# A change to a kernel

A Trainium2 kernel in Tile. Each change is traced through the code before it is run; then its result is given, and at the end why.

## The inputs

The reference program's inputs, by name, type and shape:

~~~text
x: float32 [8, 112, 256]
ctx_512: float32 [8, 375, 128]
L0_attn_Wih_q: float32 [1024, 256]
L0_attn_Whh_q: float32 [1024, 256]
L0_attn_b_q: float32 [1024]
L0_attn_Wih_k: float32 [1024, 256]
L0_attn_Whh_k: float32 [1024, 256]
L0_attn_b_k: float32 [1024]
L0_attn_Wq1: float32 [64, 256]
L0_attn_bq1: float32 [64]
L0_attn_Wq2: float32 [1024, 64]
L0_attn_bq2: float32 [1024]
L0_attn_Wk1: float32 [64, 256]
L0_attn_bk1: float32 [64]
L0_attn_Wk2: float32 [256, 64]
L0_attn_bk2: float32 [256]
L0_attn_Wv: float32 [256, 256]
L0_attn_bv: float32 [256]
L0_attn_Wo: float32 [256, 1024]
L0_xattn_Wq: float32 [256, 256]
L0_xattn_bq: float32 [256]
L0_xattn_Wk: float32 [128, 256]
L0_xattn_bk: float32 [256]
L0_xattn_Wv: float32 [128, 256]
L0_xattn_bv: float32 [256]
L0_ffn_w_gate: int32 [768, 256]
L0_ffn_w_up: int32 [768, 256]
L0_ffn_w_down: int32 [256, 768]
L1_attn_Wq: float32 [256, 256]
L1_attn_bq: float32 [256]
L1_attn_Wk: float32 [256, 256]
L1_attn_bk: float32 [256]
L1_attn_Wv: float32 [256, 256]
L1_attn_bv: float32 [256]
L1_attn_Wo: float32 [256, 256]
L1_attn_bo: float32 [256]
L1_xattn_Wq: float32 [256, 256]
L1_xattn_bq: float32 [256]
L1_xattn_Wk: float32 [128, 256]
L1_xattn_bk: float32 [256]
L1_xattn_Wv: float32 [128, 256]
L1_xattn_bv: float32 [256]
L1_xattn_Wo: float32 [256, 256]
L1_xattn_bo: float32 [256]
L1_ffn_gate_w: float32 [9, 256]
L1_ffn_dyn_gate_w: float32 [8, 128, 256]
L1_ffn_dyn_up_w: float32 [8, 128, 256]
L1_ffn_dyn_down_w: float32 [8, 256, 128]
L1_ffn_sh_gate_w: float32 [1, 512, 256]
L1_ffn_sh_up_w: float32 [1, 512, 256]
L1_ffn_sh_down_w: float32 [1, 256, 512]
L2_attn_Wq: float32 [256, 1024]
L2_attn_Wk: float32 [256, 512]
L2_attn_Wv: float32 [256, 512]
L2_attn_Wo: float32 [1024, 256]
L2_xattn_ln1_g: float32 [256]
L2_xattn_ln1_b: float32 [256]
L2_xattn_ln2_g: float32 [256]
L2_xattn_ln2_b: float32 [256]
L2_xattn_a1_wq: float32 [16, 256, 32]
L2_xattn_a1_wk: float32 [16, 256, 32]
L2_xattn_a1_wv: float32 [16, 256, 32]
L2_xattn_a1_li1_w: float32 [512, 256]
L2_xattn_a1_li1_b: float32 [256]
L2_xattn_a1_lnx_g: float32 [256]
L2_xattn_a1_lnx_b: float32 [256]
L2_xattn_a1_lny_g: float32 [256]
L2_xattn_a1_lny_b: float32 [256]
L2_xattn_a1_ln3_g: float32 [256]
L2_xattn_a1_ln3_b: float32 [256]
L2_xattn_a1_li2_w: float32 [256, 1024]
L2_xattn_a1_li2_b: float32 [1024]
L2_xattn_a1_li3_w: float32 [1024, 256]
L2_xattn_a1_li3_b: float32 [256]
L2_xattn_a2_wq: float32 [16, 256, 32]
L2_xattn_a2_wk: float32 [16, 128, 32]
L2_xattn_a2_wv: float32 [16, 128, 32]
L2_xattn_a2_li1_w: float32 [512, 256]
L2_xattn_a2_li1_b: float32 [256]
L2_xattn_a2_lnx_g: float32 [256]
L2_xattn_a2_lnx_b: float32 [256]
L2_xattn_a2_lny_g: float32 [128]
L2_xattn_a2_lny_b: float32 [128]
L2_xattn_a2_ln3_g: float32 [256]
L2_xattn_a2_ln3_b: float32 [256]
L2_xattn_a2_li2_w: float32 [256, 1024]
L2_xattn_a2_li2_b: float32 [1024]
L2_xattn_a2_li3_w: float32 [1024, 256]
L2_xattn_a2_li3_b: float32 [256]
L2_ffn_w1_w: float32 [1024, 256]
L2_ffn_w1_s: float32 [1024]
L2_ffn_w2_w: float32 [1024, 256]
L2_ffn_w2_s: float32 [1024]
L2_ffn_h1_w: float32 [1024, 1024]
L2_ffn_h1_s: float32 [1024]
L2_ffn_h2_w: float32 [1024, 1024]
L2_ffn_h2_s: float32 [1024]
L2_ffn_w3_w: float32 [256, 1024]
L2_ffn_w3_s: float32 [256]
L3_attn_Wp: float32 [256, 40]
L3_attn_bp: float32 [40]
L3_attn_Wv: float32 [256, 256]
L3_attn_Wo: float32 [256, 256]
L3_xattn_Wq: float32 [256, 256]
L3_xattn_Wkv: float32 [512, 128]
L3_xattn_Wo: float32 [256, 256]
L3_ffn_gate_w: float32 [1024, 256]
L3_ffn_up_w: float32 [1024, 256]
L3_ffn_down_w: float32 [256, 1024]
L3_ffn_s_in: float32 [1]
L3_ffn_s_in_down: float32 [1]
~~~

## The kernel

This version passes the check below. Parts that the changes do not touch are left out, as marked.

~~~python
# ... lines 1 to 4 stand in the diff
from concourse import bass_isa, mybir
from concourse._compat import with_exitstack
F32 = mybir.dt.float32
I32 = mybir.dt.int32
BF16 = mybir.dt.bfloat16
I16 = mybir.dt.int16
AF = mybir.ActivationFunctionType
ALU = mybir.AluOpType
AX = mybir.AxisListType
ET = mybir.EngineType
PSUM = bass.MemoryType.PSUM
P = 128
S, NB, D = 112, 8, 256
T = S * NB
HT = T // 2
HB = NB // 2
CTX, CH, NCH, DC = 375, 125, 3, 128
COLS = 2048
NBUF = 8
NEG = -1.0e30
EPS = 1e-5
TINY = 1.1754944e-38
def _fm(w):
# ... lines 28 to 59 left out
def _weights(inp):
    def g(layer):
        return lambda name: inp[f"{layer}_{name}"]
# ... lines 63 to 163 left out
    for n in ("h1", "h2"):
        for j in range(4):
            blobs.append([(f"l2f_{n}_{j}", _fm(f(f"{n}_w")[256 * j : 256 * j + 256].T))])
    blobs.append([("l2f_w3", _fm(f("w3_w").T))])
    v2 = [(f"l2f_{n}_s", _col(f(f"{n}_s"))) for n in ("w1", "w2", "h1", "h2")]
    for pf in ("a1", "a2"):
        for n in ("lnx_g", "lnx_b", "lny_g", "lny_b", "ln3_g", "ln3_b", "li2_b"):
            v2.append((f"{pf}_{n}", _col(xa(f"{pf}_{n}"))))
# ... lines 172 to 194 left out
    return blobs, ints, raw, v0 + v1 + v2 + v3
# ... lines 196 to 222 left out
def _lay(parts, cols=None):
    at, where = 0, {}
    width = cols or sum(a.shape[1] for _, a in parts)
    out = np.zeros((P, width), np.float32)
    for name, a in parts:
        assert a.dtype == np.float32, name
        out[: a.shape[0], at : at + a.shape[1]] = a
        where[name] = (at, *a.shape)
        at += a.shape[1]
    assert at <= width
    return out, where, at
def _pack(inp):
    blobs, ints, raw, vec = _weights(inp)
    laid = [_lay(b, COLS) for b in blobs]
    where = {n: (i, *w) for i, (_, ws, _) in enumerate(laid) for n, w in ws.items()}
    v, vw, _ = _lay(vec)
    c, cw, _ = _lay(_constants())
    arrays = {
        "in_x": np.ascontiguousarray(inp["x"]),
        "in_ctx": np.ascontiguousarray(inp["ctx_512"].reshape(NB * NCH, CH, DC).swapaxes(0, 1)),
        "in_ctxT": np.ascontiguousarray(inp["ctx_512"].reshape(NB * CTX, DC).T),
        "in_w": np.stack([a for a, _, _ in laid]),
        "in_wint": np.stack(ints),
        "in_wq": np.stack(raw),
        "in_vec": v,
# ... lines 248 to 253 stand in the diff
        self.tiles, self.dead = [], 0
        self.load()
    def load(self):
        while len(self.tiles) < min(len(self.used), self.dead + NBUF):
            i = len(self.tiles)
            t = self.pool.tile([P, COLS], F32, tag="w", name=f"w{i}")
            n = self.used[i]
            self.nc.sync.dma_start(t[:, :n], self.src[i, :, :n])
            self.tiles.append(t)
    def done(self, name):
        self.dead = max(self.dead, self.where[name][0] + 1)
        self.load()
    def __call__(self, name, k=None):
        i, at, rows, cols = self.where[name]
        assert self.dead <= i < len(self.tiles), name
        ap = self.tiles[i][:rows, at : at + cols]
        return ap if k is None else ap.rearrange("p (k n) -> p k n", k=k)
class _Kernel:
    def __init__(self, ctx, tc, args, plan):
        self.tc, self.nc, self.args = tc, tc.nc, args
        nc = self.nc
        where, used, self.vw, self.cw = plan
        pool = ctx.enter_context(tc.tile_pool(name="keep", bufs=1))
        self.small = ctx.enter_context(tc.tile_pool(name="small", bufs=4))
# ... lines 278 to 285 left out
        self.vec = pool.tile([P, nv], F32, tag="vec", name="vec")
        nc.sync.dma_start(self.vec, args["in_vec"])
# ... lines 288 to 290 left out
        self.xn = pool.tile([P, NB, D], F32, tag="xn", name="xn")
        self.xnT = pool.tile([P, 2, T], F32, tag="xnT", name="xnT")
        self.ident = self.c("ident")
    def c(self, name):
        at, rows, cols = self.cw[name]
        return self.cst[:rows, at : at + cols]
    def v(self, name, i=0):
        at, rows, _ = self.vw[name]
        return self.vec[:rows, at + i : at + i + 1]
    def v8(self, name):
        at, rows, _ = self.vw[name]
        return self.vec[:rows, at : at + 8]
    def t(self, pool, shape, tag, dt=F32):
        self.n += 1
        return pool.tile(shape, dt, tag=tag, name=f"{tag}_{self.n}")
    def cp(self, out, in_):
        self.turn ^= 1
        if self.turn:
            self.nc.vector.tensor_copy(out, in_)
        else:
            self.nc.scalar.copy(out, in_)
    def mm(self, out, pairs):
# ... lines 313 to 332 stand in the diff
        st = self.t(small, [P, 24, 6], "st")
        mv = self.t(small, [P, 24, 2], "mv")
# ... lines 335 to 355 stand in the diff
                evac(self.turned(src, ps, kc, half, tag), kc, half)
# ... lines 357 to 363 stand in the diff
        tp = self.t(ps, [P, 512], tag)
        for j in range(HB):
            self.nc.tensor.transpose(
                tp[:, j * S : (j + 1) * S],
                src[:S, half * HB + j, kc * P : (kc + 1) * P],
                self.ident[:S, :S],
            )
        return tp[:, :HT]
    def tokens(self, b, src=None):
        src = self.xnT if src is None else src
        return [src[:, k, b * S : (b + 1) * S] for k in range(src.shape[1])]
    def add_to_x(self, b, ps, row=None):
        nc = self.nc
        if row is not None:
            nc.gpsimd.tensor_tensor(self.x[:S, b, :], self.x[:S, b, :], row[:S, :], ALU.add)
        nc.vector.tensor_tensor(self.x[:S, b, :], ps, self.x[:S, b, :], ALU.add)
    def softmax_rows(self, sc, work, heads, scale, mask=None):
        nc = self.nc
        e = self.t(work, [P, 4, S], "e")[:S, :heads, :]
        mx = self.t(self.small, [P, 4], "mx")[:S, :heads]
        src = sc
        if mask is not None:
# ... lines 386 to 391 left out
    def heads_T(self, e, work, ps, heads, mask=None):
# ... lines 393 to 397 left out
        src = tp[:S, : heads * S].rearrange("p (h s) -> p h s", h=heads)
        if mask is None:
            self.cp(eT, src)
# ... lines 401 to 408 left out
    def out_T(self, o, work, ps, cols):
        n = cols // P
        oT = self.t(work, [P, n, S], "oT")
        for c0 in range(0, n, 4):
# ... lines 413 to 419 left out
            self.cp(oT[:, c0 : c0 + m, :], tp[:, : m * S].rearrange("p (c s) -> p c s", c=m))
# ... lines 421 to 424 left out
        return out
    def self_psum(self, ctx):
        return ctx.enter_context(self.tc.tile_pool(name="ps_self", bufs=2, space=PSUM))
    def l0_attn(self):
        nc, tc, w = self.nc, self.tc, self.w
        with ExitStack() as outer:
            keep = outer.enter_context(tc.tile_pool(name="l0a", bufs=1))
            hs = self.t(keep, [P, 2, 2, NB, S], "hs")
            vv = self.t(keep, [P, NB, 4, 64], "vv")
            with tc.tile_pool(name="ps_l0a", bufs=2, space=PSUM) as ps, tc.tile_pool(name="l0a_x", bufs=1) as px:
                xs = self.t(px, [P, 2, S // 16, NB, 16], "xs")
                self.ln_T_mm(ps, xs)
                self.lstm(hs, xs, ps)
                w.done("l0a_b_k")
                wv = w("l0a_wv", 2)
                bv = w("l0a_bv").rearrange("p (h d) -> p h d", h=4)
                for b in range(NB):
                    pm = self.t(ps, [P, 512], "mm")[:S, :D]
                    self.mm(pm, [(x, wv[:, k, :]) for k, x in enumerate(self.tokens(b))])
                    nc.vector.tensor_tensor(
                        vv[:S, b], pm.rearrange("p (h d) -> p h d", h=4), bv[:S], ALU.add
                    )
# ... lines 447 to 453 stand in the diff
                for j in range(HB):
                    self.nc.tensor.transpose(
                        tp[:, j * S : (j + 1) * S],
                        self.xn[:S, half * HB + j, kc * P : (kc + 1) * P],
                        self.ident[:S, :S],
                    )
                bs = slice(half * HB, (half + 1) * HB)
                self.nc.vector.tensor_copy(
                    xs[:, kc, :, bs, :].rearrange("p m b r -> p b m r"),
                    tp[:, :HT].rearrange("p (b m r) -> p b m r", b=HB, r=16),
                )
                self.nc.scalar.copy(self.xnT[:, kc, half * HT : (half + 1) * HT], tp[:, :HT])
    def lstm(self, hs, xs, ps0):
        nc, tc = self.nc, self.tc
        G = range(4)
        whh = [self.w("l0a_hh_q", 2), self.w("l0a_hh_k", 2)]
        wih = [self.w("l0a_ih_q", 2), self.w("l0a_ih_k", 2)]
        bias = [self.w("l0a_b_q"), self.w("l0a_b_k")]
        pick = self.c("pick").rearrange("p (r m) -> p r m", r=16)
        with tc.tile_pool(name="ps_lstm", bufs=2, space=PSUM) as ps, tc.tile_pool(
            name="lstm", bufs=2
        ) as work, tc.tile_pool(name="lstm_c", bufs=1) as cpool:
            xw = self.t(cpool, [P, 2, S // 16, 1024], "xw")
            cell = [self.t(cpool, [P, 64], f"cell{l}") for l in range(2)]
            def inputs(m, l, half):
                cols = slice(512 * half, 512 * half + 512)
                pm = self.t(ps0, [P, 512], "mm")
                steps = [xs[:, k, m, :, :].rearrange("p b r -> p (b r)") for k in range(2)]
                self.mm(pm, [(x, wih[l][:, k, cols]) for k, x in enumerate(steps)])
# ... lines 483 to 537 left out
    def l0_attend(self, hs, vv):
        nc, tc, w = self.nc, self.tc, self.w
        wo = w("l0a_wo", 8)
        with ExitStack() as ctx:
            acts = ctx.enter_context(tc.tile_pool(name="l0a_q", bufs=1))
# ... lines 543 to 554 left out
            def unit(half, l):
                bs = slice(half * HB, (half + 1) * HB)
# ... lines 557 to 559 left out
                self.mm(pm, [(w1[:, k, :], hs[:, l, k, bs, :].rearrange("p b t -> p (b t)")) for k in range(2)])
                hids[l] = self.t(acts, [P, HT], f"hid{name}")
                nc.scalar.activation(hids[l], pm, AF.Relu, bias=self.v(f"l0a_b{name}1"))
            def pair(half, l, c):
# ... lines 564 to 566 left out
                pms = [self.t(ps, [P, 512], "tr")[:, :HT] for _ in range(2)]
# ... lines 568 to 579 left out
            def score(b, p):
# ... lines 581 to 588 left out
                for i in range(4):
                    for r in range(2):
                        rows = slice(64 * r, 64 * r + 64)
                        nc.tensor.matmul(
                            scs[b, 2 * p + r][:, i, :], qT[rows, 4 * p + i, cols], kT[rows, p, cols],
# ... lines 594 to 608 left out
            def divide(b, g):
                hs4 = slice(4 * g, 4 * g + 4)
                ri = self.t(self.small, [P, 4], "ri4")[:S]
# ... lines 612 to 644 left out
            def prepare(half):
                for l in (0, 1):
                    unit(half, l)
                    yield
                pair(half, 1, 0)
                yield
                for c in range(4):
                    pair(half, 0, c)
                    yield
            with tc.manual_schedule(engines={ET.PE, ET.DVE, ET.Activation}):
                for _ in prepare(0):
                    pass
# ... lines 657 to 659 left out
                for i in range(n + 4):
# ... lines 661 to 679 left out
                    if i < 8:
                        next(later, None)
                    if 2 <= i < n + 2:
                        attend(*slots[i - 2])
    def divided(self, out, av, hd, factor=None):
        nc = self.nc
        n = out.shape[1]
        ri = self.t(self.small, [P, 16], "ri")[:S, :n]
# ... lines 688 to 693 left out
    def l0_xattn(self):
        nc, tc, w = self.nc, self.tc, self.w
        with ExitStack() as ctx:
            acts = ctx.enter_context(tc.tile_pool(name="l0x", bufs=1))
            work = ctx.enter_context(tc.tile_pool(name="l0x_w", bufs=2))
            ps = ctx.enter_context(tc.tile_pool(name="ps_l0x", bufs=2, space=PSUM))
            cx = self.t(acts, [P, NB * NCH, DC], "cx")
            nc.sync.dma_start(cx[:CH], self.args["in_ctx"])
# ... lines 702 to 721 left out
            self.ln_T(ps)
            qT = self.t(acts, [P, T], "qT")
            rows = self.t(acts, [P, NB], "rows")[:S]
            for half in range(2):
                cols = slice(half * HT, (half + 1) * HT)
                pm = self.t(ps, [P, 512], "mm")[:, :HT]
                self.mm(pm, [(m[:, k, :], self.xnT[:, k, cols]) for k in range(2)])
# ... lines 729 to 732 left out
            nc.vector.tensor_scalar(rows, pm, qk, None, ALU.add)
# ... lines 734 to 737 left out
            def exponent(b):
                row = rows[:, b : b + 1]
                nm = self.t(self.small, [P, 1], "nm")[:S]
# ... lines 741 to 743 left out
                sus[b] = self.t(self.small, [P, 1], "su")[:S]
                nc.scalar.activation(es[b], scs.pop(b), AF.Exp, bias=nm, accum_out=sus[b])
            def turn(b):
                e = es.pop(b)
                tp = self.t(ps, [P, 512], "tr")
                for c in range(NCH):
                    nc.tensor.transpose(
                        tp[:CH, c * S : (c + 1) * S], e[:, c * CH : (c + 1) * CH], self.ident[:S, :S]
                    )
                eTs[b] = self.t(work, [P, NCH, S], "xeT")[:CH]
                nc.scalar.copy(eTs[b], tp[:CH, : NCH * S].rearrange("p (c s) -> p c s", c=NCH))
                ris[b] = self.t(self.small, [P, 1], "ri1")[:S]
                nc.vector.reciprocal(ris[b], sus.pop(b))
            def attend(b):
                eT = eTs.pop(b)
                av = self.t(ps, [P, 512], "av")[:, :S]
                self.mm(av, [(cx[:CH, b * NCH + c, :], eT[:, c, :]) for c in range(NCH)])
                oTs[b] = self.t(work, [P, S], "oT")
                nc.vector.tensor_copy(oTs[b], av)
                nc.gpsimd.tensor_tensor(self.x[:S, b, :], self.x[:S, b, :], bv[:S, :], ALU.add)
            def result(b):
                pm = self.t(ps, [P, 512], "mm")[:S, :D]
                self.mm(pm, [(oTs.pop(b), wv)])
# ... lines 767 to 777 stand in the diff
        with ExitStack() as ctx:
            wp = ctx.enter_context(tc.tile_pool(name="l0f_w", bufs=1))
            acts = ctx.enter_context(tc.tile_pool(name="l0f", bufs=2))
            ps = ctx.enter_context(tc.tile_pool(name="ps_l0f", bufs=2, space=PSUM))
            ws = []
            for i in range(3):
                wi = self.t(wp, [P, 1536], f"wi{i}", I32)
                nc.gpsimd.dma_start(wi, self.args["in_wint"][i])
                wf = self.t(wp, [P, 1536], f"wf{i}")
                nc.vector.tensor_scalar(wf, wi, 1.0 / 127.0, None, ALU.mult)
# ... lines 788 to 794 stand in the diff
                    gu = self.gate_up(ps, wg, wu, slice(c * P, (c + 1) * P), half)
                    sg = self.t(acts, [P, HT], "sg")
                    nc.scalar.activation(sg, gu[:, 0, :HT], AF.Silu)
                    nc.vector.tensor_tensor(hT[:, c, :], gu[:, 1, :HT], sg, ALU.mult)
                self.ffn_out(ps, hT, [wd[:, c, :] for c in range(6)], half)
    def gate_up(self, ps, wg, wu, cols, half):
        gu = self.t(ps, [P, 2, 512], "gu")
        toks = slice(half * HT, (half + 1) * HT)
        for i, m in enumerate((wg, wu)):
            self.mm(gu[:, i, :HT], [(m[:, k, cols], self.xnT[:, k, toks]) for k in range(2)])
        return gu
    def ffn_out(self, ps, hT, wd, half):
        for j in range(HB):
            pm = self.t(ps, [P, 512], "mm")[:S, :D]
            self.mm(pm, [(hT[:, c, j * S : (j + 1) * S], m) for c, m in enumerate(wd)])
            self.add_to_x(half * HB + j, pm)
    def head_scores(self, ps, q, k, hd):
        sc = [self.t(ps, [P, 512], f"s{j}")[:S, : 4 * S].rearrange("p (c t) -> p c t", c=4) for j in range(4)]
        for c in range(4):
            for j in range(4):
                r = slice(32 * j, 32 * j + hd)
                self.mm(sc[j][:, c, :], [(q(r, c), k(r, c))])
        return sc
# ... lines 818 to 836 left out
    def l1_attn(self):
# ... lines 838 to 840 left out
        with ExitStack() as ctx:
            acts = ctx.enter_context(tc.tile_pool(name="l1a", bufs=1))
# ... lines 843 to 853 left out
            def query_key(half, c, which):
# ... lines 855 to 857 left out
                self.mm(pm, [(m[:, k, c * P : (c + 1) * P], self.xnT[:, k, cols]) for k in range(2)])
                nc.vector.tensor_scalar(out[:, c, cols], pm, self.v(f"l1a_b{name}", c), scale, ALU.add, ALU.mult)
            def value(b):
# ... lines 861 to 883 left out
            def attend(b):
# ... lines 885 to 894 left out
                ri = self.t(self.small, [P, 16], "xri")[:S]
# ... lines 896 to 908 left out
            self.ln_T(ps, 0, "mm")
# ... lines 910 to 912 left out
            value(0)
            self.ln_T(ps, 1, "mm")
            with tc.manual_schedule(engines={ET.PE, ET.DVE, ET.Activation}):
                for b in range(NB):
# ... lines 917 to 920 left out
                    if b + 1 < NB:
                        value(b + 1)
# ... lines 923 to 934 left out
    def cross(self, name, cT, qsrc, wq, wk, wv, wo, hd, scale, finish, ctx, bq=None, bk=None, bv=None):
        nc, tc = self.nc, self.tc
        acts = ctx.enter_context(tc.tile_pool(name=f"{name}_q", bufs=1))
        work = ctx.enter_context(tc.tile_pool(name=f"{name}_w", bufs=2))
        ps1 = ctx.enter_context(tc.tile_pool(name=f"ps1_{name}", bufs=1, space=PSUM))
        ps = ctx.enter_context(tc.tile_pool(name=f"ps_{name}", bufs=2, space=PSUM))
        ps4 = ctx.enter_context(tc.tile_pool(name=f"ps4_{name}", bufs=4, space=PSUM))
        values = [self.t(acts, [P, NCH, 16, 32], f"xv{i}") for i in range(2)]
        dense = hd == 16
        nk = 2 if dense else 4
        if dense:
            for v in values:
                nc.gpsimd.memset(v, 0.0)
                nc.gpsimd.memset(v[:CH, :, :, hd : hd + 1], 1.0)
# ... lines 949 to 958 left out
        def value(b, i):
            pm = self.t(ps1, [P, 512], "mm")[:CH, : 16 * hd]
            at = b * CTX + i * CH
            self.mm(pm, [(cT[:, at : at + CH], wv)])
            src, dst = pm.rearrange("p (h d) -> p h d", h=16), values[b % 2][:CH, i, :, :hd]
            if bv is None:
                nc.vector.tensor_copy(dst, src)
            else:
                nc.vector.tensor_tensor(dst, src, bv[:CH].rearrange("p (h d) -> p h d", h=16), ALU.add)
        qT = self.t(acts, [P, 4, T], "qT")
        def query(half, c):
            cols = slice(half * HT, (half + 1) * HT)
            pm = self.t(ps1, [P, 512], "mm")[:, :HT]
            self.mm(pm, [(wq[:, k, c * P : (c + 1) * P], self.xnT[:, k, cols]) for k in range(2)])
# ... lines 973 to 977 left out
        def score(b, c):
            toks = slice(b * S, (b + 1) * S)
            es[b, c] = [self.t(ps4, [P, 512], "sc")[:S, :CTX] for _ in range(4)]
# ... lines 981 to 983 left out
        def exponent(b, c):
            if c == 0 and not dense:
                sums[b] = self.t(self.small, [P, 16], "xsu")[:S]
            for j, sc in enumerate(es[b, c]):
                nm = self.t(self.small, [P, 1], f"xnm{j}")[:S]
# ... lines 989 to 996 left out
        def turn(b, c, j):
            tp = self.t(ps, [P, 512], "tr")
            e = es[b, c][j]
            for i in range(NCH):
                nc.tensor.transpose(
                    tp[:CH, i * S : (i + 1) * S], e[:, i * CH : (i + 1) * CH], self.ident[:S, :S]
                )
            eT = self.t(work, [P, NCH, S], f"xeT{j}")[:CH]
            src = tp[:CH, : NCH * S].rearrange("p (c s) -> p c s", c=NCH)
# ... lines 1006 to 1010 left out
        def attend(b, c):
            if c == 0:
                avs[b] = self.t(ps1, [P, 512], "av")
            for i in range(NCH):
                for j in range(4):
                    nc.tensor.matmul(
                        avs[b][32 * j : 32 * j + 32, c * S : (c + 1) * S],
                        values[b % 2][:CH, i, 4 * c + j, :],
                        eTs[b, c, j][:, i, :],
                        start=i == 0,
                        stop=i == NCH - 1,
# ... lines 1022 to 1026 left out
        def summed(b):
# ... lines 1028 to 1031 left out
            ri = self.t(self.small, [P, 16], "xri")[:S]
# ... lines 1033 to 1050 left out
        for i in range(NCH):
            value(0, i)
# ... lines 1053 to 1056 left out
        steps = [(b, c) for b in range(NB) for c in range(4)]
        with tc.manual_schedule(engines={ET.PE, ET.DVE, ET.Activation}):
            score(0, 0)
            exponent(0, 0)
            for n, (b, c) in enumerate(steps):
# ... lines 1062 to 1069 left out
                if n + 1 < len(steps):
                    score(*steps[n + 1])
                turn(b, c, 3)
                if n + 1 < len(steps):
                    exponent(*steps[n + 1])
                if c < 3 and b + 1 < NB:
                    value(b + 1, c)
# ... lines 1077 to 1090 left out
    def l1_xattn(self):
        w = self.w
        bo = w("l1x_bo")
        with ExitStack() as ctx:
            self.cross(
                "l1x", self.ctxT, self.ln_T, w("l1x_wq", 2), w("l1x_wk"), w("l1x_wv"), w("l1x_wo", 4), 16, 0.25,
# ... lines 1097 to 1100 left out
    def l1_ffn(self):
        nc, tc, w = self.nc, self.tc, self.w
        with ExitStack() as ctx:
            acts = ctx.enter_context(tc.tile_pool(name="l1f", bufs=1))
            work = ctx.enter_context(tc.tile_pool(name="l1f_w", bufs=2))
            ps = ctx.enter_context(tc.tile_pool(name="ps_l1f", bufs=2, space=PSUM))
            self.ln_T(ps)
            route = self.route(ps, acts)
            gw = next(route)
# ... lines 1110 to 1116 left out
            def weights(half, gw):
# ... lines 1118 to 1124 left out
                for c in range(9):
                    yield
# ... lines 1127 to 1130 left out
            steps = []
            with tc.manual_schedule(engines={ET.PE, ET.DVE, ET.Activation}):
                for half in range(2):
                    for c in range(12):
# ... lines 1135 to 1137 left out
                        if gw is None:
                            gw = next(route)
                        elif not steps:
                            steps = [weights(0, gw), weights(1, gw)]
                        nc.vector.tensor_tensor(hTs[half][:, c, :], gu[:, 1, :HT], sg, ALU.mult)
                        for _ in range(2):
                            if steps:
                                next(steps[0], None)
                for half in range(2):
                    for _ in steps[half]:
                        pass
                    for j in range(HB):
                        pm = self.t(ps, [P, 512], "mm")[:S, :D]
                        self.mm(pm, [(hTs[half][:, c, j * S : (j + 1) * S], m) for c, m in enumerate(down)])
                        if half == 0:
                            for _ in range(4):
                                next(steps[1], None)
                        self.add_to_x(half * HB + j, pm)
        w.done("l1f_down1")
    def route(self, ps, pool):
# ... lines 1158 to 1170 left out
        yield
# ... lines 1172 to 1178 left out
        yield
# ... lines 1180 to 1190 left out
        yield
        left, ab, rw = t3("left"), t3("ab"), t3("rw")
# ... lines 1193 to 1195 left out
        for r in range(4):
# ... lines 1197 to 1212 left out
            yield
# ... lines 1214 to 1216 left out
            if r:
                tt(mu, mu, ok[:, :, r - 1], ALU.mult)
                tt(ex, sel, bc(mu), ALU.mult)
                tt(rw, rw, ex, ALU.add)
            else:
                tt(rw, sel, bc(mu), ALU.mult)
# ... lines 1223 to 1226 left out
            yield
        nc.vector.tensor_reduce(su, rw, AX.X, ALU.add)
        nc.vector.reciprocal(su, su)
        tt(rw, rw, bc(su), ALU.mult)
        mk, before = t3("mk", 9), t3("before")
        nc.vector.memset(mk[:, :, 8:9], 1.0)
        md = mk[:, :, 0:8]
        nc.vector.tensor_scalar(md, rw, 0.0, None, ALU.is_gt)
        nc.vector.memset(before[:, 0, :], 0.0)
        yield
        for b in range(1, NB):
            tt(before[:, b, :], before[:, b - 1, :], mk[:, b - 1, 0:8], ALU.add)
        yield
# ... lines 1240 to 1251 left out
        yield
# ... lines 1253 to 1256 left out
        tt(rw, rw, bc(su), ALU.mult)
        tt(ml[:, :, 0:8], rw, md, ALU.mult)
        yield ml
    def l2_attn(self):
# ... lines 1261 to 1264 left out
        with ExitStack() as ctx:
            acts = ctx.enter_context(tc.tile_pool(name="l2a", bufs=1))
            work = ctx.enter_context(tc.tile_pool(name="l2a_w", bufs=2))
            ps = self.self_psum(ctx)
            self.ln_T(ps)
            for half in range(2):
# ... lines 1271 to 1273 left out
                for out, m, n in ((qT, wq, 8), (kT, wk, 4)):
                    for c in range(n):
                        pm = self.t(ps, [P, 512], "mm")[:, :HT]
                        self.mm(pm, [(m[:, k, c * P : (c + 1) * P], self.xnT[:, k, toks]) for k in range(2)])
                        src = pm.rearrange("p (b s) -> p b s", b=HB)
                        dst = out[:, c, :].rearrange("p (b s) -> p b s", b=HB)
# ... lines 1280 to 1285 left out
                        nc.vector.tensor_tensor(dst, src, cos, ALU.mult)
                        nc.gpsimd.tensor_tensor(dst, dst, rot, ALU.add)
                for j in range(HB):
# ... lines 1289 to 1293 left out
                    self.cp(vb[:S], pm.rearrange("p (h d) -> p h d", h=4))
                    o = self.t(work, [P, 8, P], "o")
                    for g in range(2):
                        hs = range(g * 4, g * 4 + 4)
                        sc = self.scores(ps, [(qT[:, h, cols], kT[:, h // 2, cols]) for h in hs])
                        e = self.softmax_rows(sc, work, 4, scale, self.c("causal"))
                        ri = self.row_sums(e, 4)
                        eT = self.heads_T(e, work, ps, 4)
                        av = self.t(ps, [P, 512], "av")[:S].rearrange("p (h d) -> p h d", h=4)
                        for i, h in enumerate(hs):
                            self.mm(av[:, i, :], [(eT[:, i, :], vb[:S, h // 2, :])])
                        nc.vector.tensor_tensor(
                            o[:S, g * 4 : g * 4 + 4, :], av, ri[:, :, None].to_broadcast([S, 4, P]), ALU.mult
                        )
                    oT = self.out_T(o.rearrange("p h d -> p (h d)"), work, ps, 1024)
                    self.add_to_x(b, self.project(ps, b, oT, wo))
        w.done("l2a_wo")
    def row_sums(self, e, heads):
        ri = self.t(self.small, [P, 4], "rsum")[:S, :heads]
        self.nc.vector.tensor_reduce(ri, e, AX.X, ALU.add)
        self.nc.vector.reciprocal(ri, ri)
        return ri
# ... lines 1316 to 1327 stand in the diff
                out[:, kc, half * HT : (half + 1) * HT], tp,
                self.v(f"{pf}_{ln}_g", kc), self.v(f"{pf}_{ln}_b", kc), ALU.mult, ALU.add,
            )
        return evac
    def l2_xattn(self):
        nc, tc, w = self.nc, self.tc, self.w
        with ExitStack() as outer:
            keep = outer.enter_context(tc.tile_pool(name="l2x", bufs=1))
            x1 = self.t(keep, [P, NB, D], "x1")
            xo = self.t(keep, [P, NB, D], "xo")
            g, bias = w("l2x_ln1_g"), w("l2x_ln1_b")
            self.a1_attend(x1, xo, lambda half: self.affine_norm(self.x, x1, g, bias, half, twice=True))
            yT = self.t(outer.enter_context(tc.tile_pool(name="a2", bufs=1)), [P, NB * CTX], "yT")
            with tc.tile_pool(name="a2_c", bufs=1) as pool:
                cx = self.t(pool, [P, NB * NCH, DC], "cx")
                nc.sync.dma_start(cx[:CH], self.args["in_ctx"])
                self.mha_mlp("a1", xo, lambda ps, half: self.ctx_norm(cx, yT, ps, half))
            for b in range(NB):
                nc.vector.tensor_tensor(xo[:S, b, :], xo[:S, b, :], x1[:S, b, :], ALU.add)
            w.done("a1_li3")
            g2, bias2 = w("l2x_ln2_g"), w("l2x_ln2_b")
            self.a2_attend(x1, xo, yT, lambda half: self.affine_norm(xo, x1, g2, bias2, half))
            self.mha_mlp("a2", xo)
            for b in range(NB):
                nc.vector.tensor_tensor(self.x[:S, b, :], self.x[:S, b, :], x1[:S, b, :], ALU.add)
                nc.vector.tensor_tensor(self.x[:S, b, :], self.x[:S, b, :], xo[:S, b, :], ALU.add)
            w.done("a2_li3")
    def attended(self, xo, x1, bias, b, ps):
        nc = self.nc
        nc.gpsimd.tensor_tensor(xo[:S, b, :], x1[:S, b, :], bias[:S, :], ALU.add)
        nc.vector.tensor_tensor(xo[:S, b, :], ps, xo[:S, b, :], ALU.add)
    def a1_attend(self, x1, xo, norm):
# ... lines 1360 to 1363 left out
        with ExitStack() as ctx:
            acts = ctx.enter_context(tc.tile_pool(name="a1", bufs=1))
# ... lines 1366 to 1372 left out
            ex, ey = self.affine_T(self.xnT, "a1", "lnx"), self.affine_T(ynT, "a1", "lny")
            def both(tp, kc, half):
                ex(tp, kc, half)
                ey(tp, kc, half)
            def query_key(half, c, which):
                cols = slice(half * HT, (half + 1) * HT)
                out, m, src = ((qT, wq, self.xnT), (kT, wk, ynT))[which]
# ... lines 1380 to 1383 left out
            def value(b):
# ... lines 1385 to 1437 left out
            def result(b):
                oT = oTs.pop(b)
                self.attended(xo, x1, w("a1_li1_b"), b, self.project(ps1, b, [oT[:, c, :] for c in range(4)], li1))
            norm(0)
            self.transposed(self.xn, ps1, both, (0,))
# ... lines 1443 to 1445 left out
            value(0)
            norm(1)
            self.transposed(self.xn, ps1, both, (1,))
            with tc.manual_schedule(engines={ET.PE, ET.DVE, ET.Activation}):
                for b in range(NB):
                    score(b)
                    if b < 4:
                        query_key(1, b, 0)
                    if b > 0:
                        denominators(b - 1)
                    if b > 1:
                        result(b - 2)
                    shifted(b)
                    if b < 4:
                        query_key(1, b, 1)
                    exponent(b)
                    if b > 0:
                        attend(b - 1)
                    if b + 1 < NB:
                        value(b + 1)
                denominators(NB - 1)
                result(NB - 2)
                attend(NB - 1)
# ... lines 1469 to 1475 stand in the diff
            for c in range(NCH):
                self.nc.tensor.transpose(
                    tp[:, c * CH : (c + 1) * CH], cx[:CH, b * NCH + c, :], self.ident[:CH, :CH]
                )
            self.nc.vector.tensor_scalar(
                yT[:, b * CTX : (b + 1) * CTX], tp[:, :CTX],
                self.v("a2_lny_g"), self.v("a2_lny_b"), ALU.mult, ALU.add,
            )
    def a2_attend(self, x1, xo, yT, norm):
        w = self.w
        evac = self.affine_T(self.xnT, "a2", "lnx")
        def tokens(ps, half):
            norm(half)
            self.transposed(self.xn, ps, evac, (half,))
        with ExitStack() as ctx:
            self.cross(
                "a2", yT, tokens, w("a2_wq", 2), w("a2_wk"), w("a2_wv"), w("a2_li1", 4), 32, float(32**-0.5),
                lambda b, ps: self.attended(xo, x1, w("a2_li1_b"), b, ps), ctx,
            )
    def mha_mlp(self, pf, xo, meanwhile=None):
        nc, tc, w = self.nc, self.tc, self.w
        li2, li3, b3 = w(f"{pf}_li2", 2), w(f"{pf}_li3", 8), w(f"{pf}_li3_b")
        with ExitStack() as ctx:
            acts = ctx.enter_context(tc.tile_pool(name=f"{pf}_m", bufs=2))
# ... lines 1500 to 1506 stand in the diff
                hT = self.t(acts, [P, 8, HT], "hT")
                for c in range(8):
                    pm = self.t(ps, [P, 512], "mm")[:, :HT]
                    self.mm(pm, [(li2[:, k, c * P : (c + 1) * P], self.xnT[:, k, toks]) for k in range(2)])
                    nc.scalar.activation(hT[:, c, :], pm, AF.Gelu, bias=self.v(f"{pf}_li2_b", c))
                if meanwhile:
                    meanwhile(ps, half)
                for j in range(HB):
                    b = half * HB + j
                    pm = self.t(ps, [P, 512], "mm2")[:S, :D]
                    self.mm(pm, [(hT[:, c, j * S : (j + 1) * S], li3[:, c, :]) for c in range(8)])
                    nc.gpsimd.tensor_tensor(xo[:S, b, :], xo[:S, b, :], b3[:S, :], ALU.add)
                    nc.vector.tensor_tensor(xo[:S, b, :], pm, xo[:S, b, :], ALU.add)
    def open_l3(self, ctx):
        pool = ctx.enter_context(self.tc.tile_pool(name="keep_l3", bufs=1))
        self.ident16 = self.t(pool, [P, P], "ident16", BF16)
        self.nc.vector.tensor_copy(self.ident16, self.ident)
        self.wq = [self.t(pool, [P, 2048], f"wq{i}", BF16) for i in range(3)]
        self.igs = self.t(pool, [P, 4], "igs")
    def l2_ffn(self):
        nc, tc, w = self.nc, self.tc, self.w
        with ExitStack() as ctx:
            acts = ctx.enter_context(tc.tile_pool(name="l2f", bufs=2))
# ... lines 1530 to 1533 left out
            next(l3)
            self.ln_T(ps)
# ... lines 1536 to 1547 left out
            for n in ("h1", "h2"):
                src, hT = hT, self.t(acts, [P, 8, T], "hT")
                for j in range(4):
                    m = w(f"l2f_{n}_{j}", 8)
# ... lines 1552 to 1558 left out
                    w.done(f"l2f_{n}_{j}")
                    if j % 2:
                        next(l3, None)
# ... lines 1562 to 1569 left out
    def l3_attn(self):
# ... lines 1571 to 1574 left out
        with ExitStack() as ctx:
            acts = ctx.enter_context(tc.tile_pool(name="l3a", bufs=1))
# ... lines 1577 to 1606 left out
            def nodes_T(b, on):
# ... lines 1608 to 1614 left out
                dst = nT[:, :, b * S : (b + 1) * S]
                on(dst, tp[:, : 4 * S].rearrange("p (c s) -> p c s", c=4))
            vbs, sTs, eTs, avs, oTs = {}, {}, {}, {}, {}
            def value(b):
# ... lines 1619 to 1662 left out
            self.ln_T(ps, 0, "mm")
            paths(0)
            tree(0)
            self.ln_T(ps, 1, "mm")
            for b in range(HB):
                nodes_T(b, self.cp)
            value(0)
            with tc.manual_schedule(engines={ET.PE, ET.DVE, ET.Activation}):
                for b in range(NB):
# ... lines 1672 to 1681 left out
                    if b + 1 < NB:
                        value(b + 1)
# ... lines 1684 to 1692 left out
    def l3_xattn(self):
        w = self.w
        with ExitStack() as ctx:
            self.cross(
                "l3x", self.ctxT, self.ln_T, w("l3x_wq", 2), w("l3x_wk"), w("l3x_wv"), w("l3x_wo", 4), 16, 0.25,
# ... lines 1698 to 1700 left out
    def block_max(self, pool, src, rows, n, row):
        nb, k = n // 16, row // 16
        e, a = 16, src.rearrange("p (r e k) -> p r e k", e=16, k=k)
        while e > 1:
            e //= 2
            out = self.t(pool, [P, nb * e], f"qm{nb * e}")[:rows]
# ... lines 1707 to 1710 left out
    def quantise(self, pool, src, dst, rows, n, row, gs, amax=None, mag=None):
# ... lines 1712 to 1715 left out
        def bc(a):
            return a.rearrange("p (r k) -> p r k", k=k)[:, :, None, :].to_broadcast([rows, nb // k, 16, k])
        def sm(tag, dt=F32):
            return self.t(pool, [P, nb], f"q{tag}{nb}", dt)[:rows]
        if amax is None:
            amax = self.block_max(pool, mag, rows, n, row)
            yield
# ... lines 1723 to 1735 left out
        yield
        a = self.t(pool, [P, n], f"qa{n}")[:rows]
        b, m = (self.t(pool, [P, n], f"q{i}{n}", BF16)[:rows] for i in "bp")
        nc.vector.tensor_tensor(wide(a), wide(src), bc(z), ALU.mult)
        yield
        high = a.bitcast(I16).rearrange("p (n two) -> p n two", two=2)[:, :, 1]
        nc.vector.tensor_scalar(b.bitcast(I16), high, 1, None, ALU.bitwise_or)
        yield
# ... lines 1744 to 1746 left out
        yield
        nc.vector.tensor_tensor(b, b, m, ALU.add)
        nc.vector.tensor_tensor(b, b, m, ALU.subtract)
        yield
        for at in range(0, n, 1024):
            part = slice(at, at + 1024)
            half = s16[:, at // 16 : at // 16 + 64].rearrange("p (r k) -> p r k", k=k)
            nc.vector.tensor_tensor(
                wide(dst[:, part]), wide(b[:, part]),
                half[:, :, None, :].to_broadcast([rows, 64 // k, 16, k]), ALU.mult,
            )
            yield
    def l3_weights(self, pool, ps):
# ... lines 1760 to 1764 left out
        def rounded(i, nk, no):
# ... lines 1766 to 1779 left out
            for h in range(2):
                cols = slice(h * 1024, (h + 1) * 1024)
                am = amax[:, h * 64 : (h + 1) * 64]
                for _ in self.quantise(pool, raws[i][:, cols], flat[:, cols], P, 1024, nk * P, gs, am):
                    pass
        def turned(i, nk, no):
            out = self.wq[i].rearrange("p (k n) -> p k n", k=nk)
            for k in range(nk):
                tp = self.t(ps, [P, 1024], "tr", BF16)
                for o in range(no):
                    nc.tensor.transpose(tp[:, o * P : (o + 1) * P], wqs[i][:, o, k * P : (k + 1) * P], self.ident16)
                nc.vector.tensor_copy(out[:, k, :], tp[:, : no * P])
        sizes = ((2, 8), (2, 8), (8, 2))
        loaded(0)
        yield
        for i in range(4):
            if i > 0:
                turned(i - 1, *sizes[i - 1])
            if i < 3:
                rounded(i, *sizes[i])
            if i < 2:
                loaded(i + 1)
            yield
    def l3_ffn(self):
        nc, tc = self.nc, self.tc
        g, u = (m.rearrange("p (k n) -> p k n", k=2) for m in self.wq[:2])
        d = self.wq[2].rearrange("p (k n) -> p k n", k=8)
        with ExitStack() as ctx:
            acts = ctx.enter_context(tc.tile_pool(name="l3f", bufs=1))
            pool = ctx.enter_context(tc.tile_pool(name="l3f_x", bufs=1))
            work = ctx.enter_context(tc.tile_pool(name="l3f_h", bufs=2))
            ps = ctx.enter_context(tc.tile_pool(name="ps_l3f", bufs=2, space=PSUM))
            s_in, s_down = self.v("l3f_s_in"), self.v("l3f_s_in_down")
            sc = self.t(acts, [P, 3], "sc")
            inv = self.t(acts, [P, 2], "inv")
            nc.vector.reciprocal(inv[:, 0:1], s_in)
            nc.vector.reciprocal(inv[:, 1:2], s_down)
            for i, j in enumerate((0, 0, 1)):
                nc.vector.tensor_tensor(sc[:, i : i + 1], self.igs[:, i : i + 1], inv[:, j : j + 1], ALU.mult)
            xq = self.t(acts, [P, NB, D], "xq", BF16)
            xqT = self.t(acts, [P, 2, T], "xqT", BF16)
# ... lines 1821 to 1827 stand in the diff
                        self.x[:S, b0 + j, :].rearrange("p (k e) -> p k e", e=16),
                        mv[:S, j, 0:1], rs[:, j : j + 1], ALU.subtract, ALU.mult,
                    )
                flat = [a[:S, bs, :].rearrange("p b d -> p (b d)") for a in (self.xn, xq)]
                mag = self.t(pool, [P, 2, 1024], "mag")[:S, 0, :]
                nc.scalar.activation(mag, flat[0], AF.Abs)
                for _ in self.quantise(pool, *flat, S, HB * D, D, s_in[:S], mag=mag):
                    pass
                tp = self.t(ps, [P, 2, HT], "tr16", BF16)
                for kc in range(2):
                    for j in range(HB):
                        nc.tensor.transpose(
                            tp[:, kc, j * S : (j + 1) * S],
                            xq[:S, b0 + j, kc * P : (kc + 1) * P],
                            self.ident16[:S, :S],
                        )
                nc.scalar.copy(xqT[:, :, half * HT : (half + 1) * HT], tp)
            hids, mags, ys = {}, {}, {}
            def hidden(b0):
                hids[b0] = self.t(work, [P, 2, 1024], "hid")[:S]
                mags[b0] = self.t(pool, [P, 2, 1024], "mag")[:S]
                for j in range(2):
                    xb = self.tokens(b0 + j, xqT)
                    for i in range(2):
# ... lines 1852 to 1861 left out
                        yield
# ... lines 1863 to 1873 left out
            with tc.manual_schedule(engines={ET.PE, ET.DVE, ET.Activation}):
                for _ in hidden(0):
                    pass
                for b0 in range(0, NB, 2):
# ... lines 1878 to 1881 left out
                    for step, _ in enumerate(self.quantise(pool, *flat, S, 2048, 1024, s_down[:S], mag=mag)):
# ... lines 1883 to 1885 left out
                        if step >= 2:
                            next(later, None)
# ... lines 1888 to 1905 left out
def kernel(**inputs):
    import concourse.bacc as _bacc
    from concourse.bass_utils import run_bass_kernel_spmd as _run
# ... lines 1909 to 1919 left out
~~~

## The check

Each version is built for the chip and then run in the instruction-level simulator with its race detector on. The run must end, and the outputs must be finite and agree with the reference within bounds. A version can fail by a data race, a semaphore race, a deadlock, NaN or inf, wrong values, a read of memory that it has not written, or a refusal by the build. The simulator fills memory that was never written with NaN and refuses most reads of bytes that still belong to an earlier tile. Tile gives a tile its slot at its first write; tiles of one tag take their slots in the order in which the code first writes them, while other ready work may be reordered; a deadlock over slots is found when the kernel is built.

## Change 1, to the kernel above

~~~diff
--- before.py
+++ after.py
@@ -1,4 +1,5 @@
 from contextlib import ExitStack
+from itertools import islice
 import numpy as np
 import concourse.bass as bass
 import concourse.tile as tile
@@ -248,6 +249,12 @@
         "in_const": c,
     }
     return arrays, (where, [n for _, _, n in laid], vw, cw)
+def drain(steps):
+    while True:
+        try:
+            next(steps)
+        except StopIteration as stop:
+            return stop.value
 class _Ring:
     def __init__(self, nc, pool, src, where, used):
         self.nc, self.pool, self.src, self.where, self.used = nc, pool, src, where, used
@@ -313,20 +320,22 @@
         for i, (lhsT, rhs) in enumerate(pairs):
             self.nc.tensor.matmul(out, lhsT, rhs, start=i == 0, stop=i == len(pairs) - 1)
     def rsqrt(self, var, rows, n):
-        nc, small = self.nc, self.small
-        va, r0, w, p, rs = (self.t(small, [P, 24], tag)[:rows, :n] for tag in ("va", "r0", "rw", "rp", "rs"))
-        vec = nc.vector
+        va, r0, w, p, rs = (self.t(self.small, [P, 24], tag)[:rows, :n] for tag in ("va", "r0", "rw", "rp", "rs"))
+        vec = self.nc.vector
         vec.tensor_scalar(va, var, EPS, None, ALU.add)
         vec.tensor_scalar(r0.bitcast(I32), va.bitcast(I32), 1, None, ALU.logical_shift_right)
         vec.tensor_scalar(r0.bitcast(I32), r0.bitcast(I32), -1.0, float(0x5F300000), ALU.mult, ALU.add)
+        yield
         root = 0.446405130**0.5
         vec.scalar_tensor_tensor(w, r0, root, va, ALU.mult, ALU.mult)
         vec.tensor_tensor(w, w, r0, ALU.mult)
         vec.scalar_tensor_tensor(p, w, -1.38883461 / root, w, ALU.add, ALU.mult)
+        yield
         vec.scalar_tensor_tensor(p, p, 1.94247540, r0, ALU.add, ALU.mult)
         vec.scalar_tensor_tensor(w, p, -0.5, va, ALU.mult, ALU.mult)
         vec.tensor_tensor(w, w, p, ALU.mult)
         vec.scalar_tensor_tensor(rs, w, 1.5, p, ALU.add, ALU.mult)
+        yield
         return rs
     def stats(self, src, rows, n, twice=False):
         nc, small = self.nc, self.small
@@ -335,21 +344,25 @@
         for i in range(n):
             nc.vector.bn_stats(st[:rows, i, :], src[:rows, i, :])
             nc.vector.bn_aggr(mv[:rows, i, :], st[:rows, i, :])
+            yield
         var = mv[:rows, :n, 1]
-        rs = self.rsqrt(var, rows, n)
+        rs = yield from self.rsqrt(var, rows, n)
         if twice:
             v2 = self.t(small, [P, 24], "v2")[:rows, :n]
             nc.vector.tensor_tensor(v2, rs, rs, ALU.mult)
             nc.vector.tensor_tensor(v2, v2, var, ALU.mult)
-            nc.vector.tensor_tensor(rs, rs, self.rsqrt(v2, rows, n), ALU.mult)
+            r2 = yield from self.rsqrt(v2, rows, n)
+            nc.vector.tensor_tensor(rs, rs, r2, ALU.mult)
         return mv, rs
     def normalise(self, src, dst, rows=S, n=NB, twice=False):
-        mv, rs = self.stats(src, rows, n, twice)
+        mv, rs = yield from self.stats(src, rows, n, twice)
         for i in range(n):
             self.nc.vector.tensor_scalar(
                 dst[:rows, i, :], src[:rows, i, :], mv[:rows, i, 0:1], rs[:, i : i + 1],
                 ALU.subtract, ALU.mult,
             )
+            if i % 2:
+                yield
     def transposed(self, src, ps, evac, halves=(0, 1), tag="tr"):
         for half in halves:
             for kc in range(2):
@@ -357,7 +370,7 @@
     def ln_T(self, ps, half=None, tag="tr"):
         for h in (0, 1) if half is None else (half,):
             bs = slice(h * HB, (h + 1) * HB)
-            self.normalise(self.x[:, bs, :], self.xn[:, bs, :], n=HB)
+            drain(self.normalise(self.x[:, bs, :], self.xn[:, bs, :], n=HB))
             for kc in range(2):
                 self.cp(self.xnT[:, kc, h * HT : (h + 1) * HT], self.turned(self.xn, ps, kc, h, tag))
     def turned(self, src, ps, kc, half, tag="tr"):
@@ -447,7 +460,7 @@
             self.l0_attend(hs, vv)
         w.done("l0a_bv")
     def ln_T_mm(self, ps, xs):
-        self.normalise(self.x, self.xn)
+        drain(self.normalise(self.x, self.xn))
         for half in range(2):
             for kc in range(2):
                 tp = self.t(ps, [P, 512], "mm")
@@ -767,11 +780,16 @@
                 nc.vector.scalar_tensor_tensor(
                     self.x[:S, b, :], pm, ris.pop(b), self.x[:S, b, :], ALU.mult, ALU.add
                 )
+            following = self.normalise(self.x[:, :HB, :], self.xn[:, :HB, :], n=HB)
             with tc.manual_schedule(engines={ET.PE, ET.DVE, ET.Activation}):
                 for i in range(NB + 3):
                     for stage, b in ((score, i), (turn, i - 1), (attend, i - 2), (exponent, i), (result, i - 3)):
                         if 0 <= b < NB:
                             stage(b)
+                    if i >= NB - 1:
+                        for _ in islice(following, 3):
+                            pass
+                drain(following)
         w.done("l0a_wo")
     def l0_ffn(self):
         nc, tc = self.nc, self.tc
@@ -788,7 +806,9 @@
                 ws.append(wf)
             wg, wu = (x.rearrange("p (k n) -> p k n", k=2) for x in ws[:2])
             wd = ws[2].rearrange("p (k n) -> p k n", k=6)
-            self.ln_T(ps)
+            for kc in range(2):
+                self.cp(self.xnT[:, kc, :HT], self.turned(self.xn, ps, kc, 0))
+            self.ln_T(ps, 1)
             for half in range(2):
                 hT = self.t(acts, [P, 6, HT], "hT")
                 for c in range(6):
@@ -1316,12 +1336,12 @@
     def affine_norm(self, src, dst, g, bias, half, twice=False):
         nc = self.nc
         bs = slice(half * HB, (half + 1) * HB)
-        self.normalise(src[:, bs, :], dst[:, bs, :], n=HB, twice=twice)
+        drain(self.normalise(src[:, bs, :], dst[:, bs, :], n=HB, twice=twice))
         for b in range(half * HB, (half + 1) * HB):
             on = nc.gpsimd if b % 2 else nc.vector
             on.tensor_tensor(dst[:S, b, :], dst[:S, b, :], g[:S, :], ALU.mult)
             on.tensor_tensor(dst[:S, b, :], dst[:S, b, :], bias[:S, :], ALU.add)
-        self.normalise(dst[:, bs, :], self.xn[:, bs, :], n=HB)
+        drain(self.normalise(dst[:, bs, :], self.xn[:, bs, :], n=HB))
     def affine_T(self, out, pf, ln):
         def evac(tp, kc, half):
             self.nc.vector.tensor_scalar(
@@ -1469,7 +1489,7 @@
                 result(NB - 1)
     def ctx_norm(self, cx, yT, ps, step):
         if step == 0:
-            self.normalise(cx, cx, CH, NB * NCH)
+            drain(self.normalise(cx, cx, CH, NB * NCH))
             return
         for b in range(NB):
             tp = self.t(ps, [P, 512], "tr")
@@ -1500,7 +1520,7 @@
             ps = ctx.enter_context(tc.tile_pool(name=f"ps_{pf}m", bufs=2, space=PSUM))
             for half in range(2):
                 bs = slice(half * HB, (half + 1) * HB)
-                self.normalise(xo[:, bs, :], self.xn[:, bs, :], n=HB)
+                drain(self.normalise(xo[:, bs, :], self.xn[:, bs, :], n=HB))
                 self.transposed(self.xn, ps, self.affine_T(self.xnT, pf, "ln3"), (half,))
             for half in range(2):
                 toks = slice(half * HT, (half + 1) * HT)
@@ -1821,7 +1841,7 @@
             for half in range(2):
                 b0 = half * HB
                 bs = slice(b0, b0 + HB)
-                mv, rs = self.stats(self.x[:, bs, :], S, HB)
+                mv, rs = drain(self.stats(self.x[:, bs, :], S, HB))
                 for j in range(HB):
                     nc.vector.tensor_scalar(
                         self.xn[:S, b0 + j, :].rearrange("p (e k) -> p k e", e=16),
~~~

### Trace

**Step 1. The hunks in order.**
- Import: `islice` is new.
- `drain(steps)`: runs a generator to its end and returns its return value.
- `rsqrt`: becomes a generator with three yields. The tags va, r0, rw, rp, rs of pool `small` (bufs=4) stay.
- `stats`: yields once per block and uses `yield from` on `rsqrt`. It touches tags st, mv, v2.
- `normalise`: becomes a generator that yields after odd i.
- `ln_T`, `ln_T_mm`, `affine_norm` (twice), `ctx_norm`, `mha_mlp`, `l3_ffn`: the calls are wrapped in `drain`.
- `l0_xattn`: `following` normalises x blocks 0 to 3 into xn blocks 0 to 3, inside the manual schedule, from i = 7.
- `l0_ffn`: `ln_T(ps)` becomes two `turned`/`cp` pairs for half 0, then `ln_T(ps, 1)`.

**Step 2. Does `drain` deliver the values?** `next(steps)` repeats until `StopIteration as stop`, then `return stop.value`. For `rsqrt`, `return rs` sends rs through `rs = yield from self.rsqrt(var, rows, n)`. For `stats`, `return mv, rs` reaches `mv, rs = yield from self.stats(...)` in `normalise`, and the unpacking in `l3_ffn`. In the `twice` branch `r2` replaces the inline call and is multiplied into rs as before. All values arrive.

**Step 3. Is some caller left undrained?** A bare call to a generator function would emit nothing, and xn would stay stale or unwritten. The printed callers of `normalise` are `ln_T`, `ln_T_mm`, two in `affine_norm`, `ctx_norm`, `mha_mlp`, and the new `following`. The one outside caller of `stats` is `l3_ffn`. `rsqrt` is called only from `stats`. Every one is drained or delegated. `ctx_norm` passes `(cx, cx, CH, NB * NCH)` in the same positions: rows 125, n 24, which fits the 24-wide tiles. Left-out lines could hold another call; that cannot be settled from the page, and no printed line suggests one.

**Step 4. How many yields has `following`, and where do they fall?** With n = HB = 4, `stats` yields 4, `rsqrt` yields 3, and `normalise` yields at i = 1 and 3, so 2. The total is 9. The loop runs i = 0 to 10, and `if i >= NB - 1` is true for 7, 8, 9, 10.
- i = 7: three resumptions emit bn_stats/bn_aggr for blocks 0, 1, 2.
- i = 8: block 3; then the first rsqrt group (va, r0); then the second (w, p).
- i = 9: the third rsqrt group with rs; then xn blocks 0 and 1; then blocks 2 and 3.
- i = 10: the generator ends and the `for` stops.

`islice(following, 3)` takes exactly three items and does not pull a fourth, nor does it close the generator, since `following` still holds it. `drain(following)` on the exhausted generator gets StopIteration at once and returns None, which is unused. Nothing is emitted twice or skipped.

**Step 5. Are x blocks 0 to 3 final when read?** The writers in this function are `nc.gpsimd.tensor_tensor(self.x[:S, b, :], ..., bv...)` in `attend(b)`, at i = b + 2, and the `scalar_tensor_tensor` in `result(b)`, at i = b + 3. For b = 3 these are i = 5 and i = 6. At i = 7 the stages run first (attend(5), result(4)), and only then the first bn_stats on block 0. The later writes, attend up to 7 and result up to 7, name blocks 4 to 7. So the statistics see final values. Block 3, read at i = 8, was finished at i = 6.

**Step 6. Is there an ordering hazard on the Vector queue?** The Trainium skill says, in the VectorE page, that a same-engine read after write is not made safe by the DRAIN. The new reads of x[0..3] follow Vector writes, and the rsqrt chain has such pairs internally. All of them go through tile objects whose accesses Tile records, and Tile emits the semaphores, so the interleaving adds no untracked pair. In the manual schedule each new instruction depends only on work traced earlier, so fixed order cannot close a cycle. The yield points leave the relative order inside the chain alone.

**Step 7. Could pool slots run out or cross?** The interleaved stages use tags nm, su, ri1 of `small`, with xeT, oT, and the PSUM tags tr, mm, av. `following` uses st, mv, va, r0, rw, rp, rs. The printed lines share no tag between the two, and the generator allocates one tile per tag with bufs=4. Earlier tiles of these tags have their last readers in `ln_T_mm` or the earlier `ln_T`, before the loop. There is no slot wait on something issued later, and no PSUM tile is held. Storage is unchanged, since every tag already exists.

**Step 8. Who still reads old xn when it is overwritten at i = 9?** `self.ln_T(ps)` before the loop transposes xn into xnT, and the query matmuls read `self.xnT`. Those transposes come earlier, so the new write is an ordinary write after read on a tracked tile. The printed loop stages (turn, attend, result) read e, cx, eT, oTs, and never xn.

**Step 9. Does `l0_ffn` build the same xnT?** `turned(self.xn, ps, kc, 0)` binds half = 0 and tag = "tr", and transposes `src[:S, half * HB + j, ...]`, blocks 0 to 3, written at i = 9. It returns `tp[:, :HT]`, 448 columns, into `self.xnT[:, kc, :HT]`, the same slice that `ln_T` gives for h = 0. Then `ln_T(ps, 1)` normalises blocks 4 to 7 and fills columns 448 to 895. `w.done("l0a_wo")` loads ring tiles and writes neither x nor xn, and the lines between write only wi and wf. The order of layer calls in the left-out driver is unseen; l0_xattn directly before l0_ffn is what the code implies. The count of `cp` calls remains four, so engine alternation is kept. The copies read one PSUM input and write SBUF, which is legal on both engines.

**Step 10. Are operands or shapes new in kind?** `self.x[:, :HB, :]` with `src[:rows, i, :]` gives [112, 256], as in `ln_T`. `rs[:, i : i + 1]` is a per-partition scalar on partitions 0 to 111, starting in the same quadrant as its data. Nothing new meets the hardware rules.

**Step 11. Weighing.** No fault was found. The riskiest new access is the bn_stats read of x blocks 0 to 3 while x is still being updated. It is closed by `if i >= NB - 1` standing after the stage loop, when result(3) has already been issued at i = 6. The residue is an unseen undrained caller or an unusual driver order. The forecast is that this version builds, runs and agrees with the reference.

Verdict before the run: it passes the check (chance of passing: 94 in 100).

### Result

The version passed the check. It also gave the right result on a Trainium2 chip.

## Why change 1 passed

A near version produced NaN or inf:

~~~text
NonfiniteError: mm_4_102 has 57344 nan elements, 100%
~~~

From that version to this one:

~~~diff
--- before.py
+++ after.py
@@ -461,5 +461,5 @@
         w.done("l0a_bv")
     def ln_T_mm(self, ps, xs):
-        self.normalise(self.x, self.xn)
+        drain(self.normalise(self.x, self.xn))
         for half in range(2):
             for kc in range(2):
@@ -1337,10 +1337,10 @@
         nc = self.nc
         bs = slice(half * HB, (half + 1) * HB)
-        self.normalise(src[:, bs, :], dst[:, bs, :], n=HB, twice=twice)
+        drain(self.normalise(src[:, bs, :], dst[:, bs, :], n=HB, twice=twice))
         for b in range(half * HB, (half + 1) * HB):
             on = nc.gpsimd if b % 2 else nc.vector
             on.tensor_tensor(dst[:S, b, :], dst[:S, b, :], g[:S, :], ALU.mult)
             on.tensor_tensor(dst[:S, b, :], dst[:S, b, :], bias[:S, :], ALU.add)
-        self.normalise(dst[:, bs, :], self.xn[:, bs, :], n=HB)
+        drain(self.normalise(dst[:, bs, :], self.xn[:, bs, :], n=HB))
     def affine_T(self, out, pf, ln):
         def evac(tp, kc, half):
@@ -1490,5 +1490,5 @@
     def ctx_norm(self, cx, yT, ps, step):
         if step == 0:
-            self.normalise(cx, cx, CH, NB * NCH)
+            drain(self.normalise(cx, cx, CH, NB * NCH))
             return
         for b in range(NB):
@@ -1521,5 +1521,5 @@
             for half in range(2):
                 bs = slice(half * HB, (half + 1) * HB)
-                self.normalise(xo[:, bs, :], self.xn[:, bs, :], n=HB)
+                drain(self.normalise(xo[:, bs, :], self.xn[:, bs, :], n=HB))
                 self.transposed(self.xn, ps, self.affine_T(self.xnT, pf, "ln3"), (half,))
             for half in range(2):
~~~

The change makes `normalise` a generator, so a bare call only builds an object and emits no Vector instruction. This is where it could most easily have broken. Each printed eager caller is now wrapped, for example `drain(self.normalise(self.x, self.xn))`, and `drain` runs `next(steps)` until `StopIteration`, so xn is written before its transposes.

The near version lacks that wrapper in `ln_T_mm`, `affine_norm`, `ctx_norm` and `mha_mlp`. Its message, `mm_4_102 has 57344 nan elements, 100%`, fits `ln_T_mm` best. There a tile of tag "mm" receives four transposes of 128 by 112, and 128 x 448 = 57344. Its source xn would never have been written, and the simulator fills such memory with NaN. The message names no line, but the tile's name does the work: `t` numbers its tiles, and with the bare call `l0_attn` makes hs, vv and xs before this "mm" tile, which is the fourth. A drained `normalise` would have taken numbers for its own tiles in between. The decisive rule, that calling a generator function runs none of its body, is Python's and shows in the code.

The overlapped normalisation is sound as well. `if i >= NB - 1` first holds at i = 7, after the stages of that trip, while `result(3)` was issued at i = 6. Its nine yields are used up by i = 9, the generator ends at i = 10, and `drain(following)` covers any remainder.

The trace in hindsight. The forecast was right. Step 3 decided it: it names the danger of an undrained call and goes through the printed callers; steps 2 and 5 close the return values and the early read of x. Recounted: 4 + 3 + 2 = 9 yields, resumed three at a time from i = 7; four `cp` calls before and after. Step 3 left open a caller in left-out lines, and step 9 inferred the layer order from an unseen driver. The pass shows that neither spoils the result. Step 7 spoke only for printed tags, and the pass leaves no build deadlock there.

To carry over. When a helper that emits instructions becomes a generator, check that every caller drains it, delegates to it or steps it to its end, and that interleaved steps begin only after the last write of what they read.
